# A change to a kernel

A Trainium2 kernel in raw Bass for eight cores. Each change is traced through the code before it is run; then its result is given, and at the end why.

## The inputs

From the reference program:

~~~python
kernel_name = 'mk_conv_attn_hybrid_d2_conv_nchw512_59d656'
~~~

The reference program's inputs, by name, type and shape, before any split over the cores:

~~~text
x: float32 [8, 512, 32, 32]
L0_conv_gn_w: float32 [512]
L0_conv_gn_b: float32 [512]
L0_conv_w_qkv: float32 [1536, 512]
L0_conv_b_qkv: float32 [1536]
L0_conv_w_proj: float32 [512, 512]
L0_conv_b_proj: float32 [512]
L1_attn_W_qkv: float32 [1536, 512]
L1_attn_b_qkv: float32 [1536]
L1_attn_W_out: float32 [512, 512]
L1_attn_b_out: float32 [512]
L1_ffn_qidx: int32 [512, 512]
L1_ffn_scales: float32 [4096]
L1_ffn_W: float32 [512, 512]
~~~

## The kernel

This version passes the check below. Parts that the changes do not touch are left out, as marked.

~~~python
from contextlib import ExitStack
import concourse.bass as bass
import numpy as np
from concourse import mybir
F32 = mybir.dt.float32
F32R = mybir.dt.float32r
I32 = mybir.dt.int32
ALU = mybir.AluOpType
ACT = mybir.ActivationFunctionType
AX_X = mybir.AxisListType.X
CORES = 8
P = 128
C, L = 512, 1024
CH = C // P
HEADS = 8
HD = C // HEADS
PAIRS = HEADS // 2
HALF = 512
# ... lines 19 to 21 left out
GN_EPS = 1e-5
# ... lines 23 to 32 left out
QK_ORDER = [("K", 0, 0), ("Q", 0, 0), ("Q", 0, 1), ("K", 0, 1)]
# ... lines 34 to 36 left out
PROLOGUE = QK_ORDER[:4]
# ... lines 38 to 43 left out
for _n, _tile in enumerate(QK_ORDER[7:]):
# ... lines 45 to 51 left out
BANK_USERS = list(zip(PROLOGUE, (0, 1, 2, 3)))
# ... lines 53 to 92 left out
    if k < NF4_THIN_UNIT:
        at = 2 * (k - NF4_FIRST_UNIT)
        return range(at, at + 2)
    at = NF4_EARLY + k - NF4_THIN_UNIT
    return range(at, min(at + 2, NF4_TOTAL)) if k % 2 == 0 else range(0)
def nf4_folds(k):
    if k <= NF4_THIN_UNIT:
        at = 2 * (k - NF4_FIRST_UNIT - 1) - 1
        return range(max(at, 0), max(at + 2, 0))
    if k == NF4_THIN_UNIT + 1:
        return range(NF4_EARLY - 1, NF4_EARLY + 1)
    at = NF4_EARLY + k - NF4_THIN_UNIT - 1
    return range(at, min(at + 1, NF4_TOTAL))
assert [n for k in range(UNITS) for n in nf4_steps(k)] == list(range(NF4_TOTAL))
assert [n for k in range(UNITS) for n in nf4_folds(k)] == list(range(NF4_TOTAL))
W_SUM = {k: (n // 3, n % 3 + 1) for n, k in enumerate((15, 17, 18, 22, 23, 25))}
W_CENTRE = {26: [(0, 0), (0, 1)], 27: [(0, 2), (0, 3)], 28: [(1, 0), (1, 1)], 29: [(1, 2), (1, 3)]}
W_HI = {29: (0,), 30: (1,), 31: (2, 3)}
WP_LO = {4 + c: c for c in range(CH)}
MAIN = ([("H", j) for j in range(8)] + [("K", n) for n in range(SC)] + [("V", n) for n in range(SC)]
        + [("WF", 0), ("WF", 1)] + [("M", p) for p in range(PAIRS)] + [("WF", 2), ("WF", 3)]
        + [("A", c) for c in range(CH)] + [("O", j) for j in range(8)] + [("Y", j) for j in range(8)])
MAIN_BANK = {t: n % 4 for n, t in enumerate(MAIN)}
# ... lines 116 to 124 stand in the diff
    with ExitStack() as ctx:
        def sem(name):
            return ctx.enter_context(nc.semaphore(name))
        KB = 1024
        base = -(-nc.sbuf_base // 32) * 32
        room = nc.sbuf_usable_end - base
        def place(name, at, shape, dt=F32):
            size = int(np.prod(shape[1:])) * 4
            assert at * KB + size <= room, (name, at * KB + size, room)
            return nc.alloc_sbuf_tensor_at(name, shape, dt, offset=base + int(at * KB))
        xn = place("xn", 0, [P, 2, CH, L], F32R)
        xn_scaled = place("xn_scaled", 16, [P, CH, L])
        wkv = place("wkv", 0, [P, 2, CH, 2 * C], F32R)
        wf = place("wf", 0, [P, 2, CH, C], F32R)
        wo = place("wo", 16, [P, 2, CH, C], F32R)
        wqk = [place(f"wqk{i}", 32 + 8 * i, [P, 2, CH, 2 * P], F32R) for i in range(PAIRS)]
        wkv_raw = place("wkv_raw", 32, [P, CH, 2 * C])
        wq = place("wq", 32, [P, CH, C])
        wffn_raw = place("wffn_raw", 40, [P, CH, C])
        x_res = place("x_res", 48, [P, CH, L])
        v1 = place("v1", 48, [P, 4, HEADS, HD + 1])
        rstd_rows = [place("rstd_rows1", 57, [P, L]), place("rstd_rows2", 88, [P, L])]
        wv = place("wv", 64, [P, 2, CH, C], F32R)
        nf4_early = place("nf4_early", 32, [P, 2, C])
        nf4_w = place("nf4_w", 72, [P, CH, C])
        centred_t = [place("centred_t", 64, [P, CH, HALF]), place("centred_t1", 208, [P, CH, HALF])]
# ... lines 151 to 153 left out
        scaled = place("scaled", 80, [P, 4, HALF])
# ... lines 155 to 162 left out
        probs = [place(f"probs{n}", at, [P, 2, L]) for n, at in enumerate((144, 152, 208))]
        ke = place("ke", 144, [P, SC, C])
        a_mat = place("a_mat", 144, [P, 2, CH, C], F32R)
        x_in = place("x_in", 160, [P, CH, L])
# ... lines 167 to 182 left out
        total = place("total", 201, [P, HALF])
        w_total = [total, place("w_total1", 188, [P, HALF])]
        totals = [total, place("total1", 197, [P, HALF])]
        ob_parts = place("ob_parts", 193, [P, C])
        gmat = place("gmat", 203, [P, P])
        warm = place("warm", 192.5, [P, P])
# ... lines 189 to 195 left out
        bias0 = small("bias0", [P, 5, CH])
        BQ, BK, BP, GW, GB = range(5)
# ... lines 198 to 200 left out
        neg_half = small("neg_half", [P, CH])
# ... lines 202 to 207 left out
        st = small("st", [P, CH, 2, 6])
        mv = small("mv", [P, CH, 2])
        (g_mean, dev, dev2, spread, g_var, g_rstd, g_scale, g_tmp, g_shift, wl_sum, wl_mean, wq_sum, wq_mean, k_max,
         k_inv, m_bias, ob) = (small(n, [P, CH]) for n in (
             "g_mean", "dev", "dev2", "spread", "g_var", "g_rstd", "g_scale", "g_tmp", "g_shift", "wl_sum", "wl_mean",
             "wq_sum", "wq_mean", "k_max", "k_inv", "m_bias", "ob"))
        var_eps = small("var_eps", [P, 4, 4])
        rstd = small("rstd", [P, 4, 4])
        vec_split = place("vec_split", small_at[0], [P, 2, 4], F32R)
        s_ps = [ctx.enter_context(nc.psum_tensor(f"scores{h}", [P, L], F32)) for h in range(2)]
        pv_ps = ctx.enter_context(nc.psum_tensor("pv_ps", [P, L], F32))
        fill_ps = [ctx.enter_context(nc.psum_tensor(f"fill{i}", [P, HALF], F32)) for i in range(2)]
        tile_ps = [fill_ps[0][:, :], fill_ps[1][:, :], pv_ps[:, 0:HALF], pv_ps[:, HALF:L]]
        main_ps = [fill_ps[0][:, :], fill_ps[1][:, :], s_ps[0][:, 0:HALF], s_ps[0][:, HALF:L]]
        rows_ps = s_ps[1][:, 0:HALF]
        last_ps = [main_ps[MAIN_BANK["Y", 7]][:, 0:HALF // 2], rows_ps[:, 0:HALF // 2]]
        var_ps = s_ps[1][:, HALF:HALF + 16].rearrange("p (j n) -> p j n", n=4)
        vec_ps = s_ps[1][:, HALF + 16:HALF + 32].rearrange("p (j n) -> p j n", n=4)
        ctx_ps = pv_ps[:, 0:PAIRS * (HD + 1)].rearrange("p (a n) -> p a n", n=HD + 1)
        kmax_ps = pv_ps[:, HALF:L]
        rstd_ps = [rows_ps, rows_ps, pv_ps[:, 0:HALF], pv_ps[:, HALF:L]]
        const_loaded, x_loaded, qk_loaded = sem("const_loaded"), [sem(f"x_loaded{i}") for i in range(CH)], [
            sem(f"qk_loaded{i}") for i in range(PAIRS)]
        k0_loaded = sem("k0_loaded")
        wv_loaded, bv0_loaded, wp_loaded, const1_loaded = (sem(n) for n in (
            "wv_loaded", "bv0_loaded", "wp_loaded", "const1_loaded"))
        nf4_q_loaded, nf4_scale_loaded, wkv_loaded, rows1_loaded = (sem(n) for n in (
# ... lines 235 to 241 stand in the diff
            "wqk_hi", "wqk_split", "wv_hi", "wv_split", "wp_hi", "wp_split"))
        ready = {k: sem(f"{k}_tile_ready") for k in ("QK", "V", "W")}
        evacuated = {k: sem(f"{k}_tile_evacuated") for k in ("QK", "V", "W")}
        qk_tile_hi = sem("qk_tile_hi")
        scores_ready, max_ready, exp_done = ([sem(f"{n}{h}") for h in range(2)] for n in (
            "scores_ready", "max_ready", "exp_done"))
        max_joined, shift_ready, weight_ready, sums_weighed, sum_ready, factor_ready = (sem(n) for n in (
            "max_joined", "shift_ready", "weight_ready", "sums_weighed", "sum_ready", "factor_ready"))
        inv_ready, vs_ready, pv_done, a_raw, a_hi, a_done = (sem(n) for n in (
            "inv_ready", "vs_ready", "pv_done", "a_raw", "a_hi", "a_done"))
        a_last = sem("a_last")
        nf4_lined, nf4_folded, nf4_scaled, nf4_zero_set = (sem(n) for n in ("nf4_lined", "nf4_folded", "nf4_scaled", "nf4_zero_set"))
        w_summed, wkv_hi, wkv_split = (sem(n) for n in ("w_summed", "wkv_hi", "wkv_split"))
        made = {k: sem(f"l1_{k}_made") for k in ("H", "K", "V", "WF", "M", "A", "O", "Y")}
        left = {k: sem(f"l1_{k}_left_psum") for k in ("H", "K", "V", "WF", "M", "A", "O", "Y")}
        t_hi, t_lo, t2_ready, t2_hi, t2_lo = (sem(n) for n in ("t_hi", "t_lo", "t2_ready", "t2_hi", "t2_lo"))
        ob_parted, total_ready, mean_ready, centred, squared, sq_total_ready = (sem(n) for n in (
            "ob_parted", "total_ready", "mean_ready", "centred", "squared", "sq_total_ready"))
        var_ready, eps_added, rstd_ready, diag_ready, rows_ready, rows_copied = (sem(n) for n in (
            "var_ready", "eps_added", "rstd_ready", "diag_ready", "rows_ready", "rows_copied"))
        max_taken, max_turned, k_max_ready, k_diag_ready, k_max_rows, k_shifted, k_exp = (sem(n) for n in (
            "max_taken", "max_turned", "k_max_ready", "k_diag_ready", "k_max_rows", "k_shifted", "k_exp"))
        ones_set, ctx_cleared, ctx_made, k_inv_ready, ctx_done = (sem(n) for n in (
            "ones_set", "ctx_cleared", "ctx_made", "k_inv_ready", "ctx_done"))
        wq_summed, wq_centred, wl_summed, wl_centred, wl_hi, wl_split, wffn_hi, wffn_split, wo_hi, wo_split = (
            sem(n) for n in ("wq_summed", "wq_centred", "wl_summed", "wl_centred", "wl_hi", "wl_split",
                             "wffn_hi", "wffn_split", "wo_hi", "wo_split"))
        pool_sum = [sem(f"pool_sum{i}") for i in range(2)]
        vec_hi, vec_lo, ones_made = sem("vec_hi"), sem("vec_lo"), sem("ones_made")
        wl_averaged, wq_averaged = sem("wl_averaged"), sem("wq_averaged")
        wf_hi, m_hi, a_mat_hi = sem("wf_hi"), sem("m_hi"), sem("a_mat_hi")
        mb_made, mb_left, ob_made, ob_ready, biased = (sem(n) for n in ("mb_made", "mb_left", "ob_made", "ob_ready", "biased"))
        scaled_ready, stored = sem("scaled_ready"), sem("stored")
        def cols(half):
            return slice(half * HALF, (half + 1) * HALF)
# ... lines 277 to 287 left out
        def _(sp):
            for i in range(2):
                sp.dma_start(x_in[:, i, :], x[i, :, :]).then_inc(x_loaded[i], 16)
            sp.dma_start(gmat[:, :], group_mean).then_inc(const_loaded, 16)
            sp.dma_start(bias0[:, :, :], vectors0).then_inc(const_loaded, 16)
            sp.dma_start(raw_qk[:, 0, 1, :, :], w_qk[0, 1, :, :, :]).then_inc(k0_loaded, 16)
            for i in range(2, CH):
                sp.dma_start(x_in[:, i, :], x[i, :, :]).then_inc(x_loaded[i], 16)
# ... lines 296 to 323 left out
            for j in range(8):
                o, half = j % CH, j // CH
                for n, part in enumerate(LAST_PARTS if j == 7 else [slice(0, HALF)]):
# ... lines 327 to 330 left out
        def _(pe):
# ... lines 332 to 341 left out
            def steps_of(chunks, passes=ALL_PASSES):
                return [len(SPLITS) * c + n for c in chunks for n in passes]
            def fill_tile(t, chunks, passes=ALL_PASSES):
                bank = tile_ps[BANK[t]]
                if 0 in chunks and 0 in passes and (before := bank_user_before(t)):
                    pe.wait_ge(*left_bank(before))
                steps = steps_of(chunks, passes)
                def input_ready(c, half):
                    if t in PROLOGUE:
# ... lines 351 to 370 left out
                if CH - 1 in chunks and 2 in passes:
                    mm.then_inc(ready[tile_count(t)[0]], 1)
            def row_pair(tiles, turn):
# ... lines 374 to 379 left out
                for at, (c, a, m) in enumerate(steps):
                    for h in range(2):
                        t = tiles[h ^ turn]
                        rows = slice(HD * h, HD * (h + 1))
# ... lines 384 to 387 left out
            def scores(k):
# ... lines 389 to 391 left out
                for half in range(2):
# ... lines 393 to 396 left out
                    for n, (a, m) in enumerate(SPLITS):
                        for h in range(2):
                            rows = slice(HD * h, HD * (h + 1))
                            mm = pe.matmul(s_ps[half][:, cols(h)], kk[rows, pair % 2, a, s * P:(s + 1) * P],
                                           qq[rows, pair % 2, m, cols(half)], start=(n == 0), stop=(n == len(SPLITS) - 1))
                    mm.then_inc(scores_ready[half], 1)
            def values(k):
# ... lines 404 to 408 left out
                    pe.wait_ge(vs_ready, 2 * k + half + 1)
                    for h in range(2):
                        mm = pe.matmul(tile_ps[bank][64 * h:64 * h + 64, :], vs[:, k % 2, half, h * HD:(h + 1) * HD],
                                       probs[k % DEEP][:, h, cols(half)], start=(s == 0), stop=(s == SC - 1))
                mm.then_inc(pv_done, 1)
            def main_bank(t):
                n = MAIN.index(t)
                if n >= 4:
                    kind, j = MAIN[n - 4]
                    pe.wait_ge(scaled_ready if kind == "Y" else left[kind], j + 1)
                return main_ps[MAIN_BANK[t]]
            def projection(j, chunks):
                o, half = j % CH, j // CH
                if 0 in chunks:
                    if j < 2:
                        last = [t for t, bank in BANK_USERS if bank == j][-1]
                        pe.wait_ge(*left_bank(last))
                    elif j < 4:
                        pe.wait_ge(exp_done[0], 2 * UNITS)
                    main_bank(("H", j))
                    pe.wait_ge(wp_split, CH)
                mm = split_product(main_ps[MAIN_BANK["H", j]], lambda a, c: wp[:, a, c, o * P:(o + 1) * P],
                                   lambda m, c: a_sb[:, m, c, cols(half)], [3 * c + n for c in chunks for n in range(3)],
# ... lines 432 to 474 stand in the diff
            prologue(three, 2, 2)
            prologue(three[:2], 3, 2)
            for c in range(2, CH):
                for n in range(2):
                    prologue([last], c, n)
            prologue(three[2:], 3, 2)
            for c in range(2, CH):
                prologue([last], c, 2)
            for duo in range(DUOS):
                first, second = FILL.get(duo, ([], []))
                scores(2 * duo)
                for t in first:
                    if t == ("V", 0):
                        fill_tile(t, WHOLE, (0, 1))
                        fill_tile(t, WHOLE, (2,))
                    elif duo in ROW_PAIRS:
                        row_pair(ROW_PAIRS[duo], 0)
                    elif duo - 1 in ROW_PAIRS:
                        row_pair(ROW_PAIRS[duo - 1], 1)
                    else:
                        fill_tile(t, WHOLE)
                for j, chunks in EARLY_H.get(duo, ()):
                    projection(j, chunks)
# ... lines 498 to 500 left out
                if duo > 0:
                    values(2 * duo - 1)
                values(2 * duo)
# ... lines 504 to 531 left out
            def tokens_product(kind, n, chunks):
                bank = main_bank((kind, n)) if 0 in chunks else main_ps[MAIN_BANK[kind, n]]
# ... lines 534 to 537 left out
                mm = split_product(bank, lambda a, c: t_split[:, a, c, n * P:(n + 1) * P], lambda m, c: wkv[:, m, c, at:at + C],
                                   steps_of(chunks))
                if CH - 1 in chunks:
# ... lines 541 to 557 left out
            def context_matrices(g):
                upper, lower = slice(0, HD), slice(HD, P)
# ... lines 560 to 586 left out
            def attention_out(j, chunks):
                o, half = j % CH, j // CH
                bank = main_bank(("O", j)) if 0 in chunks else main_ps[MAIN_BANK["O", j]]
                mm = split_product(bank, lambda a, c: a_mat[:, a, c, o * P:(o + 1) * P], lambda m, c: t_split[:, m, c, cols(half)],
                                   steps_of(chunks), (lambda c: pe.wait_ge(left["A"], c + 1)) if j == 0 else None)
                if CH - 1 in chunks:
                    mm.then_inc(made["O"], 1)
            def ffn_out(j, chunks):
                o, half = j % CH, j // CH
                bank = main_bank(("Y", j)) if 0 in chunks else main_ps[MAIN_BANK["Y", j]]
                if j == 0:
                    pe.wait_ge(left["WF"], CH)
                if j < 7:
                    mm = split_product(bank, lambda a, c: wf[:, a, c, o * P:(o + 1) * P], lambda m, c: t2_split[:, m, c, cols(half)],
                                       steps_of(chunks), lambda c: pe.wait_ge(t2_lo, CH * half + c + 1))
                    if CH - 1 in chunks:
                        mm.then_inc(made["Y"], 1)
                else:
                    pe.wait_ge(centred, CH * 4)
                    for ps, part in zip(last_ps, LAST_PARTS):
# ... lines 607 to 610 left out
            values(UNITS - 1)
# ... lines 612 to 675 left out
        def _(act):
# ... lines 677 to 686 left out
            def qk_tile(t):
# ... lines 688 to 693 left out
                add = bias0[:, BK, pair:pair + 1] if kind == "K" else bq_scaled[:, pair:pair + 1]
                nc.scalar.activation(qk_side[kind][:, pair % 2, HI, cols(half)], ps, ACT.Identity, bias=add).then_inc(qk_tile_hi, 1)
            def attention_hi(pair):
                act.wait_ge(pv_done, SC * (pair + 1))
                if pair == 0:
                    act.wait_ge(wp_split, CH)
                    act.wait_ge(qk_split, 2 * PAIRS)
                if pair < PAIRS - 1:
                    for half in range(2):
                        nc.scalar.activation(a_whole[:, pair, cols(half)], tile_ps[pv_banks(pair)[half]], ACT.Copy).then_inc(a_raw, 1)
                else:
                    for half in range(2):
                        nc.scalar.activation(a_sb[:, HI, pair, cols(half)], pv_ps[:, cols(half)], ACT.Copy).then_inc(a_hi, 1)
            def attention_hi_of_raw(pair):
                if pair == 2:
                    act.wait_ge(nf4_lined, NF4_TOTAL)
                for half in range(2):
                    act.wait_ge(a_raw, 2 * pair + half + 1)
                    nc.scalar.activation(a_sb[:, HI, pair, cols(half)], a_whole[:, pair, cols(half)], ACT.Copy).then_inc(a_hi, 1)
            def normalised(c, dst, half):
                return nc.scalar.activation(dst, x_in[:, c, cols(half)], ACT.Identity, scale=g_scale[:, c:c + 1], bias=g_shift[:, c:c + 1])
            def wv_high(c):
                act.wait_ge(wv_loaded, 16)
                nc.scalar.activation(wv[:, HI, c:c + 2, :], raw_v[:, c:c + 2, :], ACT.Copy).then_inc(wv_hi, 2)
            def xn_high(n):
                normalised(n // 2, xn[:, HI, n // 2, cols(n % 2)], n % 2).then_inc(xn_hi, 1)
# ... lines 720 to 732 stand in the diff
            wv_high(0)
            act.wait_ge(const_made, 2)
            for t in PROLOGUE[:3]:
                qk_tile(t)
            wv_high(2)
            qk_tile(PROLOGUE[3])
            def exponentials(k, half, h):
                act.wait_ge(max_ready[half], maxima_until(k, h) + 1)
                if k >= DEEP:
                    act.wait_ge(pv_done, k - DEEP + 1)
                at = k % DEEP
                nc.scalar.activation(probs[at][:, h, cols(half)], s_ps[half][:, cols(h)], ACT.Exp, bias=neg_max[:, at, half, h:h + 1],
                                     accum_out=row_sum[:, at, half, h:h + 1]).then_inc(exp_done[half], 1)
            def half_weights(k):
                act.wait_ge(shift_ready, k + 1)
                at = k % DEEP
                nc.scalar.activation(half_weight[:, at, :, :], max_shift[:, at, :, :], ACT.Exp).then_inc(weight_ready, 1)
            for k in range(UNITS):
                exponentials(k, 0, 0)
                exponentials(k, 0, 1)
                exponentials(k, 1, 0)
                exponentials(k, 1, 1)
                half_weights(k)
# ... lines 756 to 776 left out
            def square(job, chunks=WHOLE):
                for c in chunks:
# ... lines 779 to 839 left out
        def _(dve):
            def split_qk_weight(pair, n):
# ... lines 842 to 844 left out
                at = slice(n * P, (n + 1) * P)
                hi, lo, raw = wqk[pair][:, HI, :, at].bitcast(F32), wqk[pair][:, LO, :, at], raw_qk[:, pair, n, :, :]
                nc.vector.scalar_tensor_tensor(out=lo, in0=raw, scalar=(Q_SCALE, 1.0)[n], in1=hi, op0=ALU.mult,
                                               op1=ALU.subtract).then_inc(qk_split, 1)
# ... lines 849 to 851 left out
            def qk_tile(t):
# ... lines 853 to 856 left out
                add = bias0[:, BK, pair:pair + 1] if kind == "K" else bq_scaled[:, pair:pair + 1]
                nc.vector.scalar_tensor_tensor(out=side[:, pair % 2, LO, cols(half)], in0=ps, scalar=add,
                                               in1=side[:, pair % 2, HI, cols(half)].bitcast(F32), op0=ALU.add, op1=ALU.subtract)\
                    .then_inc(evacuated["QK"], 1)
            def v_tile(t):
# ... lines 862 to 866 left out
                nc.vector.tensor_tensor(v_sb[:, s, :], tile_ps[BANK[t]], bv0_rows[:, :], ALU.add)\
# ... lines 868 to 874 left out
            def maximum(k, half):
                dve.wait_ge(scores_ready[half], k + 1)
                if k in HEAD_BY_HEAD:
                    for h in range(2):
                        nc.vector.tensor_reduce(neg_max[:, k % DEEP, half, h:h + 1], s_ps[half][:, cols(h)], AX_X, ALU.max, negate=True)\
                            .then_inc(max_ready[half], 1)
                    return
                nc.vector.tensor_reduce(neg_max[:, k % DEEP, half, :], s_ps[half][:, :].rearrange("p (h n) -> p h n", h=2), AX_X,
# ... lines 883 to 891 left out
            def nf4_fold(step):
# ... lines 893 to 897 left out
                if j == PIECES - 1:
                    dve.wait_ge(nf4_folded, step)
                    if c == 0:
                        dve.wait_ge(ready["V"], SC)
                    nc.vector.scalar_tensor_tensor(out=nf4_w[:, c, :], in0=table, scalar=0.0, in1=upper, op0=ALU.min, op1=ALU.add)\
                        .then_inc(nf4_folded, 1)
                    return
                first, part = NF4_LINES[j + 1]
                line = upper if j == 0 else nf4_line[:, NF4_SLOT[j + 1], :]
                dve.wait_ge(nf4_lined, PIECES * c + j + 2)
                if part == "B":
                    if j > 0:
                        dve.wait_ge(nf4_folded, step - 1)
                    before = nf4_zero[:, 0:1].to_broadcast([P, C]) if j == 0 else upper
                    ins = nc.vector.scalar_tensor_tensor(out=upper, in0=line, scalar=NF4[first], in1=before, op0=ALU.add, op1=ALU.max)
                else:
                    if j > 1:
                        dve.wait_ge(nf4_folded, step - 1)
                    ins = nc.vector.scalar_tensor_tensor(out=table, in0=line, scalar=NF4[first], in1=table, op0=ALU.add, op1=ALU.min)
                ins.then_inc(nf4_folded, 1)
            def w_centre(half, c):
                dve.wait_ge(ready["W"], half + 1)
                part = wkv_raw[:, c, cols(half)]
                nc.vector.tensor_tensor(part, part, tile_ps[BANK["W", half]], ALU.subtract)\
                    .then_inc(evacuated["W"], 1)
            nc.vector.memset(warm[:, :], 0.0).then_inc(warm_set, 1)
# ... lines 924 to 961 stand in the diff
                c, half = n // 2, n % 2
                if n in SCALED_BY_ACT:
                    dve.wait_ge(x_scaled_act, SCALED_BY_ACT.index(n) + 1)
                else:
                    dve.wait_ge(x_scaled, SCALED_BY_DVE.index(n) + 1)
                dve.wait_ge(xn_hi, n + 1)
# ... lines 968 to 987 stand in the diff
            xn_whole(5)
            xn_low(4)
            xn_whole(6)
            xn_low(5)
            xn_low(6)
            xn_low(7)
            evacuate(PROLOGUE)
            for k in range(UNITS):
                duo, place = k // 2, k % 2
                maximum(k, 0)
                if place == 1:
                    reciprocal_sum(k - 1)
                maximum(k, 1)
                joint_maximum(k)
                if place == 0 and k > 0:
                    reciprocal_sum(k - 1)
                if place == 1:
                    evacuate(tiles_of("QK", duo, 0))
                evacuate(tiles_of("V", duo, place))
                for step in nf4_folds(k):
                    nf4_fold(step)
                for half, c in W_CENTRE.get(k, ()):
# ... lines 1010 to 1014 left out
            for c in range(CH):
                dve.wait_ge(wkv_hi, c + 1)
                nc.vector.tensor_tensor(wkv[:, LO, c, :], wkv_raw[:, c, :], wkv[:, HI, c, :].bitcast(F32), ALU.subtract)\
                    .then_inc(wkv_split, 1)
            for half in range(2):
                dve.wait_ge(a_hi, 2 * (PAIRS - 1) + half + 1)
                dve.wait_ge(ready["W"], 2)
                nc.vector.tensor_tensor(a_sb[:, LO, PAIRS - 1, cols(half)], pv_ps[:, cols(half)],
                                        a_sb[:, HI, PAIRS - 1, cols(half)].bitcast(F32), ALU.subtract).then_inc(a_last, 1)
            def token(j):
# ... lines 1025 to 1027 left out
                nc.vector.scalar_tensor_tensor(out=tok[:, o, cols(half)], in0=main_ps[MAIN_BANK["H", j]],
                                               scalar=bias0[:, BP, o:o + 1], in1=x_res[:, o, cols(half)],
                                               op0=ALU.add, op1=ALU.add).then_inc(left["H"], 1)
            def token_lo(j):
                o, half = j % CH, j // CH
                dve.wait_ge(t_hi, j + 1)
                nc.vector.tensor_tensor(t_split[:, LO, o, cols(half)], tok[:, o, cols(half)],
                                        t_split[:, HI, o, cols(half)].bitcast(F32), ALU.subtract).then_inc(t_lo, 1)
            def centre(job):
# ... lines 1037 to 1039 left out
                for c in range(CH):
                    nc.vector.tensor_tensor(centred_t[job % 2][:, c, :], tok[:, c, cols(job % 2)], rows_ps, ALU.subtract)\
                        .then_inc(centred, 1)
            def add_eps(job):
                dve.wait_ge(var_ready, job + 1)
                nc.vector.tensor_scalar(var_eps[:, job, :], var_ps[:, job, :], LN_EPS, None, ALU.add).then_inc(eps_added, 1)
            def identity_times(vec, n):
                nc.vector.tensor_copy(vec_split[:, HI, :], vec).then_inc(vec_hi, 1)
                dve.wait_ge(vec_hi, n + 1)
                nc.vector.tensor_tensor(vec_split[:, LO, :], vec, vec_split[:, HI, :].bitcast(F32), ALU.subtract).then_inc(vec_lo, 1)
                dve.wait_ge(vec_lo, n + 1)
                return nc.vector.tensor_tensor(diag[:, :, :, :].rearrange("p s a n -> p (s a) n"),
                                               cst[:, IDENT, :].unsqueeze(1).to_broadcast([P, 8, P]),
                                               vec_split[:, :, :].bitcast(F32).rearrange("p s a -> p (s a)").unsqueeze(2)
                                               .to_broadcast([P, 8, P]), ALU.mult)
# ... lines 1055 to 1061 left out
            def keys(n):
# ... lines 1063 to 1066 left out
                nc.vector.scalar_tensor_tensor(out=ke[:, n, :], in0=main_ps[MAIN_BANK["K", n]], scalar=rstd[:, n // 4, n % 4:n % 4 + 1],
                                               in1=bk_rows[:, :], op0=ALU.mult, op1=ALU.add).then_inc(left["K"], 1)
# ... lines 1069 to 1074 left out
            def vals(n):
# ... lines 1076 to 1080 left out
                nc.vector.scalar_tensor_tensor(out=v1[:, n % 4, :, 0:HD],
# ... lines 1082 to 1084 left out
                                               op0=ALU.mult, op1=ALU.add).then_inc(left["V"], 1)
            def shift_keys(n):
                dve.wait_ge(k_max_rows, 1)
                nc.vector.tensor_tensor(ke[:, n, :], ke[:, n, :], kmax_ps, ALU.subtract).then_inc(k_shifted, 1)
            def matrix_lo(kind, n, dst, signal):
                dve.wait_ge(signal, n + 1)
                nc.vector.tensor_tensor(dst[:, LO, n, :], main_ps[MAIN_BANK[kind, n]], dst[:, HI, n, :].bitcast(F32),
                                        ALU.subtract).then_inc(left[kind], 1)
# ... lines 1093 to 1123 left out
            nc.vector.tensor_scalar(wl_mean[:, :], wl_sum[:, :], 1.0 / C, None, ALU.mult).then_inc(wl_averaged, 1)
            dve.wait_ge(wl_averaged, 1)
            for c in range(CH):
                nc.vector.tensor_scalar(nf4_w[:, c, :], nf4_w[:, c, :], wl_mean[:, c:c + 1], None, ALU.subtract).then_inc(wl_centred, 1)
# ... lines 1128 to 1145 left out
            nc.vector.tensor_scalar(wq_mean[:, :], wq_sum[:, :], 1.0 / C, None, ALU.mult).then_inc(wq_averaged, 1)
            vals(6)
            dve.wait_ge(wq_averaged, 1)
            for c in range(CH):
                nc.vector.tensor_scalar(wq[:, c, :], wq[:, c, :], wq_mean[:, c:c + 1], None, ALU.subtract).then_inc(wq_centred, 1)
# ... lines 1151 to 1155 left out
            for h in range(2):
                rows = slice(64 * h, 64 * h + 64)
                ins = nc.vector.tensor_tensor(ctx_sb[rows, :, rows], ctx_ps[rows, :, 0:HD],
                                              k_inv[rows, :].unsqueeze(2).to_broadcast([64, PAIRS, HD]), ALU.mult)
            ins.then_inc(ctx_done, 1)
# ... lines 1161 to 1168 left out
            for p in range(PAIRS):
                if p == 0:
                    ins = nc.vector.tensor_scalar(ob_parts[:, :], wo_raw[:, 0, :], m_bias[:, 0:1], None, ALU.mult)
                else:
                    dve.wait_ge(ob_parted, p)
                    ins = nc.vector.scalar_tensor_tensor(out=ob_parts[:, :], in0=wo_raw[:, p, :], scalar=m_bias[:, p:p + 1],
                                                         in1=ob_parts[:, :], op0=ALU.mult, op1=ALU.add)
                ins.then_inc(ob_parted, 1)
# ... lines 1177 to 1180 left out
            nc.vector.tensor_tensor(ob[:, :], vec_ps[:, 1, :], bias1[:, BO1, :], ALU.add).then_inc(ob_ready, 1)
            dve.wait_ge(ob_ready, 1)
            for o in range(CH):
                nc.vector.tensor_scalar(tok[:, o, :], tok[:, o, :], ob[:, o:o + 1], None, ALU.add).then_inc(biased, 1)
            for c in range(1, CH):
                matrix_lo("A", c, a_mat, a_mat_hi)
            def token2(j):
# ... lines 1188 to 1192 left out
                nc.vector.tensor_tensor(scaled[:, j % 4, :], main_ps[MAIN_BANK["O", j]], rstd_rows[0][:, cols(half)], ALU.mult)\
# ... lines 1194 to 1197 left out
                nc.vector.tensor_tensor(part, scaled[:, j % 4, :], part, ALU.add).then_inc(t2_ready, 1)
            def token2_lo(j):
                o, half = j % CH, j // CH
                dve.wait_ge(t2_hi, j + 1)
                nc.vector.tensor_tensor(t2_split[:, LO, o, cols(half)], tok[:, o, cols(half)],
                                        t2_split[:, HI, o, cols(half)].bitcast(F32), ALU.subtract).then_inc(t2_lo, 1)
            def result(j):
# ... lines 1205 to 1210 left out
                parts = list(zip(last_ps, LAST_PARTS)) if j == 7 else [(main_ps[MAIN_BANK["Y", j]], slice(0, HALF))]
                for n, (ps, part) in enumerate(parts):
                    dve.wait_ge(made["Y"], j + n + 1)
                    nc.vector.tensor_tensor(scaled[:, j % 4, part], ps, rstd_rows[1][:, cols(half)][:, part],
                                            ALU.mult).then_inc(scaled_ready, 1)
                    dve.wait_ge(scaled_ready, j + n + 1)
                    tokens = tok[:, o, cols(half)][:, part]
                    nc.vector.tensor_tensor(tokens, scaled[:, j % 4, part], tokens, ALU.add).then_inc(left["Y"], 1)
# ... lines 1219 to 1225 left out
            token2_lo(3)
            token2(4)
            centre(2)
            token2(5)
            token2_lo(4)
            token2(6)
            token2_lo(5)
            token2(7)
            token2_lo(6)
            token2_lo(7)
            add_eps(2)
            rstd_diagonal(2)
            centre(3)
            result(0)
            result(1)
            result(2)
            add_eps(3)
            result(3)
            rstd_diagonal(3)
            for j in range(4, 8):
                result(j)
        @block.gpsimd
        def _(pool):
# ... lines 1249 to 1260 stand in the diff
            pool.wait_ge(xn_lo, 8)
            for c in range(CH):
                pool.wait_ge(wv_hi, c + 1)
                nc.gpsimd.tensor_tensor(wv[:, LO, c, :], raw_v[:, c, :], wv[:, HI, c, :].bitcast(F32), ALU.subtract)\
                    .then_inc(wv_split, 1)
            def attention_lo(pair, half):
                pool.wait_ge(a_hi, 2 * pair + half + 1)
                nc.gpsimd.tensor_tensor(a_sb[:, LO, pair, cols(half)], a_whole[:, pair, cols(half)],
                                        a_sb[:, HI, pair, cols(half)].bitcast(F32), ALU.subtract).then_inc(a_done, 1)
            def nf4_line_of(step):
                c, j = step // PIECES, step % PIECES
                first, slope = NF4_LINES[j][0], NF4_SLOPE[j]
                if NF4_LINES[j] == (6, "A"):
                    first = 7
                if step == 0:
                    pool.wait_ge(nf4_q_loaded, 16)
                    pool.wait_ge(ready["QK"], 4)
                elif step == NF4_EARLY:
                    pool.wait_ge(ready["V"], SC)
                if j == 1 and c > 1:
                    pool.wait_ge(nf4_folded, PIECES * (c - 1))
                elif 2 <= j <= 4 and c > 0:
                    pool.wait_ge(nf4_folded, PIECES * (c - 1) + j + 3)
# ... lines 1284 to 1287 left out
                nc.gpsimd.tensor_scalar(dst, nf4_q[:, c, :], -float(first), slope, ALU.add, ALU.mult).then_inc(nf4_lined, 1)
            def shifts(k):
                pool.wait_ge(max_joined, k + 1)
                at = k % DEEP
                nc.gpsimd.tensor_tensor(max_shift[:, at, :, :], joint_max[:, at, :].unsqueeze(1).to_broadcast([P, 2, 2]),
                                        neg_max[:, at, :, :], ALU.subtract).then_inc(shift_ready, 1)
            def joined_sums(k):
# ... lines 1295 to 1298 left out
                nc.gpsimd.tensor_tensor(weighed_sum[:, at, :, :], half_weight[:, at, :, :], row_sum[:, at, :, :], ALU.mult)\
                    .then_inc(sums_weighed, 1)
                pool.wait_ge(sums_weighed, k + 1)
                nc.gpsimd.tensor_tensor(sum_both[:, at, :], weighed_sum[:, at, 0, :], weighed_sum[:, at, 1, :], ALU.add)\
                    .then_inc(sum_ready, 1)
            def scaled_values(k):
                pair, s, at = k // SC, k % SC, k % DEEP
                pool.wait_ge(inv_ready, k + 1)
                nc.gpsimd.tensor_tensor(factor[:, at, :, :], half_weight[:, at, :, :],
                                        inv_sum[:, at, :].unsqueeze(1).to_broadcast([P, 2, 2]), ALU.mult).then_inc(factor_ready, 1)
# ... lines 1309 to 1313 left out
                for half in range(2):
                    nc.gpsimd.tensor_tensor(vs[:, k % 2, half, :].rearrange("p (h d) -> p h d", h=2),
                                            v_sb[:, s, pair * P:(pair + 1) * P].rearrange("p (h d) -> p h d", h=2),
                                            factor[:, at, half, :].unsqueeze(2).to_broadcast([P, 2, HD]), ALU.mult).then_inc(vs_ready, 1)
            def w_sum(half, c):
# ... lines 1319 to 1326 left out
                nc.gpsimd.tensor_tensor(w_total[half][:, :], wkv_raw[:, 0, cols(half)] if c == 1 else w_total[half][:, :],
                                        wkv_raw[:, c, cols(half)], ALU.add).then_inc(w_summed, 1)
            for k in range(UNITS):
# ... lines 1330 to 1349 left out
                if k in WP_LO:
                    c = WP_LO[k]
                    pool.wait_ge(wp_hi, 1)
                    nc.gpsimd.tensor_tensor(wp[:, LO, c, :], raw_p[:, c, :], wp[:, HI, c, :].bitcast(F32), ALU.subtract)\
# ... lines 1354 to 1358 left out
            def add_chunk(job, squares, c):
# ... lines 1360 to 1375 left out
                nc.gpsimd.tensor_tensor(buffer[:, :], part[0] if c == 1 else buffer[:, :], part[1], ALU.add).then_inc(done, 1)
# ... lines 1377 to 1394 left out
            for c in range(CH):
                blocks = nf4_w[:, c, :].rearrange("p (k n) -> p k n", n=NF4_BLOCK)
                nc.gpsimd.tensor_tensor(blocks, blocks, nf4_scale[:, c, :].unsqueeze(2).to_broadcast([P, C // NF4_BLOCK, NF4_BLOCK]),
                                        ALU.mult).then_inc(nf4_scaled, 1)
            def weight_lo(dst, raw, hi_made, split):
                pool.wait_ge(hi_made, 1)
                for c in range(CH):
                    nc.gpsimd.tensor_tensor(dst[:, LO, c, :], raw[:, c, :], dst[:, HI, c, :].bitcast(F32), ALU.subtract).then_inc(split, 1)
# ... lines 1403 to 1454 left out
~~~

## The check

Each version is built for the chip and then run in the instruction-level simulator with its race detector on. The run must end, and the outputs must be finite and agree with the reference within bounds. A version can fail by a data race, a semaphore race, a deadlock, NaN or inf, wrong values, a read of memory that it has not written, or a refusal by the build. The simulator fills memory that was never written with NaN and refuses most reads of bytes that still belong to an earlier tile. The race detector takes semaphore waits and drains, with what follows from them, as order. Queue order serves between TensorE's matmuls and transposes, except in the row-tile case below; on another engine it does not order a compute instruction's write after an earlier compute instruction's read, whatever the distance. It also counts as data races, when nothing orders them, two engines on one PSUM bank and 32-partition quadrant, reads included; two matmuls from different row tiles of one tiling mode into one bank and quadrant; and two Pool instructions in which different Q7 cores both read or both write the same 16 partitions, the cores being counted from each operand's start partition. A wait on an engine's compute instruction covers its earlier compute instructions. Most reads of SBUF or PSUM bytes last written under another tensor's name are refused, padding included.

## Change 1, to the kernel above

~~~diff
--- before.py
+++ after.py
@@ -116,9 +116,11 @@
 WO_HEADS = (0, 2, 3, 1, 4, 6, 7, 5)
 DEEP = 3
 LAST_PARTS = (slice(0, HALF // 2), slice(HALF // 2, HALF))
-WARM_UP = (3, 2, 6)
-SCALED_BY_ACT = (1, 2, 3, 7)
-SCALED_BY_DVE = (0, 4, 5, 6)
+WARM_UP = (3, 2, 2)
+BRIDGE = 5
+SCALED_BY_ACT = (0, 1, 2, 3, 7)
+SCALED_BY_DVE = (4, 5, 6)
+CHAINS = ((0,), (1,), (2, 3))
 GN_STEPS = 9
 def program(nc, x, w_qk, w_v, w_proj, b_v0, vectors0, group_mean,
             w_kv, w_q, w_out, w_ffn, qidx, scales, b_k1, b_v1, vectors1, consts, out):
@@ -235,7 +237,8 @@
             "nf4_q_loaded", "nf4_scale_loaded", "wkv_loaded", "rows1_loaded"))
         res_loaded = [sem(f"res_loaded{i}") for i in range(CH)]
         wq_loaded, wffn_loaded, wo_loaded = sem("wq_loaded"), sem("wffn_loaded"), sem("wo_loaded")
-        const_made, stats_done, gn_chain, gn_tile = sem("const_made"), sem("stats_done"), sem("gn_chain"), sem("gn_tile")
+        const_made, stats_done, gn_tile = sem("const_made"), sem("stats_done"), sem("gn_tile")
+        gn_chain = [sem(f"gn_chain{g}") for g in range(len(CHAINS))]
         gn_power, x_scaled, x_scaled_act, xn_hi = sem("gn_power"), sem("x_scaled"), sem("x_scaled_act"), sem("xn_hi")
         xn_lo, warm_set = sem("xn_lo"), sem("warm_set")
         qk_hi, qk_split, wv_hi, wv_split, wp_hi, wp_split = (sem(n) for n in (
@@ -432,43 +435,46 @@
                                    lambda c: pe.wait_ge(a_done, 2 * c + half + 1) if c < CH - 1 else pe.wait_ge(a_last, half + 1))
                 if CH - 1 in chunks:
                     mm.then_inc(made["H"], 1)
-            def warm_up(count):
+            def warm_up(count, at=HALF):
                 for _ in range(count):
-                    pe.matmul(pv_ps[:, HALF:HALF + P], warm[:, :], warm[:, :], start=True, stop=True)
+                    pe.matmul(pv_ps[:, at:at + P], warm[:, :], warm[:, :], start=True, stop=True)
             def group_tile(g, column, values):
-                pe.wait_ge(gn_chain, GN_STEPS * g + (1, 5)[column])
-                pe.matmul(s_ps[column][:, 2 * g:2 * g + 2], gmat[:, :], values, start=True, stop=True).then_inc(gn_tile, 1)
+                pe.wait_ge(gn_chain[g], (1, 5)[column])
+                pe.matmul(s_ps[column][:, CHAINS[g][0]:CHAINS[g][-1] + 1], gmat[:, :], values, start=True, stop=True).then_inc(gn_tile, 1)
             def group_means(g):
-                group_tile(g, 0, mv[:, 2 * g:2 * g + 2, 0])
+                group_tile(g, 0, mv[:, CHAINS[g][0]:CHAINS[g][-1] + 1, 0])
             def group_spreads(g):
-                group_tile(g, 1, spread[:, 2 * g:2 * g + 2])
+                group_tile(g, 1, spread[:, CHAINS[g][0]:CHAINS[g][-1] + 1])
             three, last = PROLOGUE[:3], PROLOGUE[3]
             def prologue(tiles, c, n):
                 for t in tiles:
                     fill_tile(t, [c], (n,))
             pe.wait_ge(warm_set, 1)
-            pe.wait_ge(x_loaded[1], 16)
+            pe.wait_ge(x_loaded[0], 16)
             warm_up(WARM_UP[0])
             pe.wait_ge(const_loaded, 32)
             group_means(0)
             warm_up(WARM_UP[1])
             group_spreads(0)
             warm_up(WARM_UP[2])
-            for n in range(2):
-                prologue(three[:1], 0, n)
-                prologue([last], 0, n)
-            for n in range(2):
-                prologue(three[:1], 1, n)
             group_means(1)
-            for n in range(2):
-                prologue([last], 1, n)
+            group_spreads(1)
+            for t in (three[0], last):
+                for n in range(2):
+                    prologue([t], 0, n)
+            warm_up(BRIDGE, 0)
+            for t in (three[0], last):
+                for n in range(2):
+                    prologue([t], 1, n)
+            group_means(2)
             for c in range(2):
                 prologue(three[1:], c, 0)
-            group_spreads(1)
+            prologue([three[0], last], 0, 2)
+            group_spreads(2)
             for c in range(2):
                 prologue(three[1:], c, 1)
-            for c in range(2):
-                prologue(PROLOGUE, c, 2)
+            prologue(three[1:], 0, 2)
+            prologue(PROLOGUE, 1, 2)
             for c in range(2, CH):
                 for n in range(2):
                     prologue(three, c, n)
@@ -720,13 +726,18 @@
             def xn_whole(n):
                 normalised(n // 2, xn_scaled[:, n // 2, cols(n % 2)], n % 2).then_inc(x_scaled_act, 1)
             qk_weight_high(0, 1)
-            act.wait_ge(gn_chain, GN_STEPS)
-            for n in range(4):
+            act.wait_ge(gn_chain[0], GN_STEPS)
+            for n in range(2):
+                xn_high(n)
+            for n in range(2):
+                xn_whole(n)
+            act.wait_ge(gn_chain[1], GN_STEPS)
+            for n in range(2, 4):
                 xn_high(n)
             qk_weight_high(0, 0)
-            for n in range(1, 4):
+            for n in range(2, 4):
                 xn_whole(n)
-            act.wait_ge(gn_chain, 2 * GN_STEPS)
+            act.wait_ge(gn_chain[2], GN_STEPS)
             for n in range(4, 8):
                 xn_high(n)
             xn_whole(7)
@@ -924,38 +935,43 @@
             nc.vector.memset(neg_half[:, :], -0.5).then_inc(const_made, 1)
             nc.vector.memset(nf4_zero[:, :], 0.0).then_inc(nf4_zero_set, 1)
             def statistics(i):
+                half_statistics(i, 0)
+                half_statistics(i, 1)
+                aggregate(i)
+            def half_statistics(i, half):
                 dve.wait_ge(x_loaded[i], 16)
-                for half in range(2):
-                    nc.vector.bn_stats(st[:, i, half, :], x_in[:, i, cols(half)]).then_inc(stats_done, 1)
+                nc.vector.bn_stats(st[:, i, half, :], x_in[:, i, cols(half)]).then_inc(stats_done, 1)
+            def aggregate(i):
                 dve.wait_ge(stats_done, 2 * (i + 1))
                 ins = nc.vector.bn_aggr(mv[:, i, :], st[:, i, :, :])
-                if i % 2 == 1:
-                    ins.then_inc(gn_chain, 1)
+                for chain, chunks in zip(gn_chain, CHAINS):
+                    if chunks[-1] == i:
+                        ins.then_inc(chain, 1)
             def deviations(g):
-                at = slice(2 * g, 2 * g + 2)
+                at = slice(CHAINS[g][0], CHAINS[g][-1] + 1)
                 dve.wait_ge(gn_tile, 2 * g + 1)
-                nc.vector.tensor_tensor(dev[:, at], mv[:, at, 0], s_ps[0][:, at], ALU.subtract).then_inc(gn_chain, 1)
+                nc.vector.tensor_tensor(dev[:, at], mv[:, at, 0], s_ps[0][:, at], ALU.subtract).then_inc(gn_chain[g], 1)
                 dve.wait_ge(const_loaded, 32)
-                nc.vector.tensor_tensor(g_tmp[:, at], s_ps[0][:, at], bias0[:, GW, at], ALU.mult).then_inc(gn_chain, 1)
-                dve.wait_ge(gn_chain, GN_STEPS * g + 2)
-                nc.vector.tensor_tensor(dev2[:, at], dev[:, at], dev[:, at], ALU.mult).then_inc(gn_chain, 1)
-                dve.wait_ge(gn_chain, GN_STEPS * g + 4)
-                nc.vector.tensor_tensor(spread[:, at], dev2[:, at], mv[:, at, 1], ALU.add).then_inc(gn_chain, 1)
+                nc.vector.tensor_tensor(g_tmp[:, at], s_ps[0][:, at], bias0[:, GW, at], ALU.mult).then_inc(gn_chain[g], 1)
+                dve.wait_ge(gn_chain[g], 2)
+                nc.vector.tensor_tensor(dev2[:, at], dev[:, at], dev[:, at], ALU.mult).then_inc(gn_chain[g], 1)
+                dve.wait_ge(gn_chain[g], 4)
+                nc.vector.tensor_tensor(spread[:, at], dev2[:, at], mv[:, at, 1], ALU.add).then_inc(gn_chain[g], 1)
             def variances(g):
-                at = slice(2 * g, 2 * g + 2)
+                at = slice(CHAINS[g][0], CHAINS[g][-1] + 1)
                 dve.wait_ge(gn_tile, 2 * g + 2)
-                nc.vector.tensor_scalar(g_var[:, at], s_ps[1][:, at], GN_EPS, None, ALU.add).then_inc(gn_chain, 1)
+                nc.vector.tensor_scalar(g_var[:, at], s_ps[1][:, at], GN_EPS, None, ALU.add).then_inc(gn_chain[g], 1)
             def scale_and_shift(g):
-                at = slice(2 * g, 2 * g + 2)
+                at = slice(CHAINS[g][0], CHAINS[g][-1] + 1)
                 dve.wait_ge(gn_power, g + 1)
-                nc.vector.tensor_tensor(g_tmp[:, at], g_tmp[:, at], g_rstd[:, at], ALU.mult).then_inc(gn_chain, 1)
-                nc.vector.tensor_tensor(g_scale[:, at], g_rstd[:, at], bias0[:, GW, at], ALU.mult).then_inc(gn_chain, 1)
-                dve.wait_ge(gn_chain, GN_STEPS * g + 7)
-                nc.vector.tensor_tensor(g_shift[:, at], bias0[:, GB, at], g_tmp[:, at], ALU.subtract).then_inc(gn_chain, 1)
+                nc.vector.tensor_tensor(g_tmp[:, at], g_tmp[:, at], g_rstd[:, at], ALU.mult).then_inc(gn_chain[g], 1)
+                nc.vector.tensor_tensor(g_scale[:, at], g_rstd[:, at], bias0[:, GW, at], ALU.mult).then_inc(gn_chain[g], 1)
+                dve.wait_ge(gn_chain[g], 7)
+                nc.vector.tensor_tensor(g_shift[:, at], bias0[:, GB, at], g_tmp[:, at], ALU.subtract).then_inc(gn_chain[g], 1)
             def xn_whole(n):
                 c, half = n // 2, n % 2
                 if n == 4:
-                    dve.wait_ge(gn_chain, 2 * GN_STEPS)
+                    dve.wait_ge(gn_chain[2], GN_STEPS)
                 nc.vector.tensor_scalar(xn_scaled[:, c, cols(half)], x_in[:, c, cols(half)], g_scale[:, c:c + 1],
                                         g_shift[:, c:c + 1], ALU.mult, ALU.add).then_inc(x_scaled, 1)
             def xn_low(n):
@@ -968,20 +984,26 @@
                 nc.vector.tensor_tensor(xn[:, LO, c, cols(half)], xn_scaled[:, c, cols(half)], xn[:, HI, c, cols(half)].bitcast(F32),
                                         ALU.subtract).then_inc(xn_lo, 1)
             statistics(0)
-            statistics(1)
             deviations(0)
+            half_statistics(1, 0)
             nc.vector.tensor_scalar(bq_scaled[:, :], bias0[:, BQ, :], Q_SCALE, None, ALU.mult).then_inc(const_made, 1)
             variances(0)
+            half_statistics(1, 1)
+            aggregate(1)
             scale_and_shift(0)
-            statistics(2)
+            deviations(1)
+            half_statistics(2, 0)
+            variances(1)
+            half_statistics(2, 1)
+            aggregate(2)
+            scale_and_shift(1)
             statistics(3)
-            xn_whole(0)
-            deviations(1)
+            xn_low(0)
+            deviations(2)
             split_qk_weight(0, 0)
-            variances(1)
-            xn_low(0)
+            variances(2)
             xn_low(1)
-            scale_and_shift(1)
+            scale_and_shift(2)
             xn_low(2)
             xn_low(3)
             xn_whole(4)
@@ -1249,12 +1271,11 @@
             def power(dst, src):
                 return nc.gpsimd.tensor_tensor(dst, src, neg_half[:, :], ALU.pow)
             pool.wait_ge(const_made, 1)
-            for g in range(2):
-                pool.wait_ge(gn_chain, GN_STEPS * g + 6)
-                nc.gpsimd.tensor_tensor(g_rstd[:, 2 * g:2 * g + 2], g_var[:, 2 * g:2 * g + 2], neg_half[:, 0:2], ALU.pow)\
-                    .then_inc(gn_power, 1)
+            for g, chunks in enumerate(CHAINS):
+                at = slice(chunks[0], chunks[-1] + 1)
+                pool.wait_ge(gn_chain[g], 6)
+                nc.gpsimd.tensor_tensor(g_rstd[:, at], g_var[:, at], neg_half[:, 0:len(chunks)], ALU.pow).then_inc(gn_power, 1)
                 if g == 0:
-                    pool.wait_ge(gn_chain, GN_STEPS)
                     pool.wait_ge(qk_hi, 1)
                     nc.gpsimd.tensor_tensor(wqk[0][:, LO, :, P:2 * P], raw_qk[:, 0, 1, :, :],
                                             wqk[0][:, HI, :, P:2 * P].bitcast(F32), ALU.subtract).then_inc(qk_split, 1)
~~~

### Trace

1. The hunks, in diff order.
 - Constants: `WARM_UP = (3, 2, 2)`, `BRIDGE = 5`, `CHAINS = ((0,), (1,), (2, 3))`; xn pieces 0 and 1 are now scaled by ACT.
 - Semaphores: one `gn_chain` becomes three.
 - PE: `warm_up` gains a column; the group matmuls index by chain; the prologue is reordered around six group matmuls instead of four.
 - ACT: two extra chain gates, plus `xn_whole(0)`.
 - DVE: `statistics` is split; deviations, variances and scale/shift run per chain; the order of calls changes.
 - Pool: three `pow` instructions; one wait on `gn_chain` removed.

2. Do the chain counts reach `GN_STEPS = 9`? Chain 0 gets 1 from `aggregate(0)`, 2 from dev, 3 from g_tmp, 4 from dev2, 5 from spread, 6 from g_var, 7 and 8 from g_tmp and g_scale, 9 from g_shift. Chains 1 and 2 count the same way; for chain 2 only `aggregate(3)` matches `chunks[-1] == i`. The waits at 1, 5, 2, 4, 6, 7 and 9 name the intended increments. All come from DVE, so these counts are sound.

3. `stats_done`: chunk 0 gives 2, `half_statistics(1, 0)` 3, `(1, 1)` 4, chunk 2 gives 6, chunk 3 gives 8. `aggregate(i)` waits for 2, 4, 6, 8. They agree. `aggregate(2)` signals nothing, but `aggregate(3)` follows it on DVE, and a wait on an engine's compute instruction covers its earlier compute instructions, so `mv[:, 2:4, 0]` is written for `group_means(2)`.

4. Can PE write the `s_ps[0]` bank while DVE reads it? `group_means(1)` waits for `gn_chain[1] >= 1`, from `aggregate(1)`, behind `deviations(0)`. `group_means(2)` waits on `aggregate(3)`, behind `deviations(1)`. For `s_ps[1]`, `group_spreads(1)` waits for count 5 in `deviations(1)`, behind `variances(0)`, and `group_spreads(2)` waits for count 5 in `deviations(2)`, behind `variances(1)`. No bank conflict there.

5. Does the bridge damage a partial sum? `warm_up(BRIDGE, 0)` writes `pv_ps[:, 0:128]`, the bank of `tile_ps[2]`, whose user is `PROLOGUE[2]`, ("Q", 0, 1). That tile begins later, in `prologue(three[1:], 0, 0)`. By then `last` is open in `pv_ps[:, HALF:L]`, another bank. The Trainium skill's PSUM page says `first_mm` clears only the bank it writes, so the open sum survives.

6. Pool: `neg_half[:, 0:1]` against `g_var[:, 0:1]` matches in shape and is in SBUF. The removed `gn_chain` wait stood before the weight split, which still waits for `qk_hi`. The location of `raw_qk` is left out; the printed operands show no new writer. The pows wait for count 6 of each chain, and `gn_power` reaches 1, 2, 3 in order.

7. Are all prologue passes still issued? Tiles `three[0]` and `last`: (c0; 0,1), (c1; 0,1), (c0; 2), (c1; 2). Tiles `three[1:]`: (c0, c1; 0), (c0, c1; 1), (c0; 2), (c1; 2). Each appears once, starting with c0 pass 0. The order of waits is a separate matter.

8. Which pass needs the low part of xn? The `SPLITS` table and the body of `input_ready` are left out, so it is derived from the passing version. There PE issued passes 0 and 1 of `three[0]` and `last`, for c0 and c1, before `group_spreads(1)`. DVE issued `variances(1)`, which waits for `gn_tile >= 4` from that matmul, before `xn_low(0)`. Had pass 0 or 1 read xn LO, PE would have waited on DVE and DVE on PE. The three passes are HI by HI and the two mixed products, so xn LO is in pass 2. The Q tiles agree: their pass 1 came after `group_spreads(1)`, while `split_qk_weight(0, 0)` ran before `variances(1)`, which fits pass 1 as the weight LO pass.

9. Now the new order on PE: `group_means(2)`; `prologue(three[1:], c, 0)`; `prologue([three[0], last], 0, 2)`; then `group_spreads(2)`. Tile `three[0]` is ("K", 0, 0), half 0, and reads xn LO piece 0. Tile `last` is ("K", 0, 1), half 1, and reads piece n = 2*0 + 1 = 1, so it needs `xn_low(1)`, when `xn_lo` becomes 2.

10. The new order on DVE: `statistics(3)`, `xn_low(0)`, `deviations(2)`, `split_qk_weight(0, 0)`, `variances(2)`, `xn_low(1)`. `xn_low(0)` waits for `x_scaled_act >= 1` and `xn_hi >= 1`, both after `gn_chain[0] >= 9` on ACT, and completes: `xn_lo` = 1. `deviations(2)` waits for `gn_tile >= 5`, given by `group_means(2)`, and completes. `variances(2)` waits for `gn_tile >= 2*2 + 2 = 6`.

11. The sixth `gn_tile` increment belongs only to `group_spreads(2)`, which sits on PE behind pass 2 of `last` at c0. That pass needs piece 1, written by `xn_low(1)`, which sits on DVE behind `variances(2)`. Could another engine supply piece 1? The printed `xn[:, LO, ...]` write is in DVE's `xn_low`, and its `xn_lo` increment too; ACT writes HI and `xn_scaled`. Does PE pull the later matmul ahead? The Trainium skill's TensorE page says only LDWEIGHTS is pulled ahead and MATMULs stay in program order. The cycle closes: PE at `xn_lo` 2, DVE at `gn_tile` 6.

12. If the hidden `input_ready` did not wait on piece 1, pass 2 would read bytes not yet written, but the passing version needed that wait too, since `xn_low(1)` came after `variances(1)` and nothing else printed orders it before the pass. The wait is therefore taken to exist.

13. Elsewhere: ACT waits for chain 0, chain 1, then chain 2 at 9; the last never arrives once DVE stops. Chains 0 and 1 finish beforehand, since PE reaches `group_spreads(1)` before any xn tile.

14. Weighing: counts, banks, the bridge and the shapes hold. The PE/DVE cycle depends on program order alone, so it would occur on every schedule, before any output is stored. The remaining doubt is the left-out wait inside `fill_tile`. The forecast is a deadlock.

Verdict before the run: it deadlocks (chance of passing: 5 in 100).

### Result

The version deadlocked.

~~~text
DeadlockException: Deadlock detected!
simulate(): machine quiescent with 18 timeline(s) still parked — deadlock:
  Core 0: PE waits for DVE, DVE waits for PE.
  Core 0: PE is stuck at I-284 (Matmult, kernel.py:343): xn_lo (Sem135) is 1 and must be >= 2. DVE I-3125 (TensorTensor, kernel.py:984) would add 1, but comes 2 instructions after I-3122, where DVE is stuck; 6 more instructions would add to it.
~~~

## Trying a fix

Step 11 found it: PE stands at `xn_lo` 1, needing 2, in pass 2 of `last`; I-3125 is `xn_low(1)`, behind `variances(2)`, I-3122. `xn_low(1)` must precede `variances(2)`; this keeps PE's new order, where moving the pass would not.

~~~diff
--- before.py
+++ after.py
@@ -1002,6 +1002,6 @@
             deviations(2)
             split_qk_weight(0, 0)
+            xn_low(1)
             variances(2)
-            xn_low(1)
             scale_and_shift(2)
             xn_low(2)
~~~

`xn_low(1)` needs only `xn_hi` and `x_scaled_act` at 2, which ACT gives after `gn_chain[0]` reaches 9, so PE gets `xn_lo` 2 and issues `group_spreads(2)`. Pieces 2 and 3 are needed only after that matmul. No count or space changes, and the order of the `xn_lo` increments stays. The remaining risk is a race that the deadlock hid, such as in left-out waits. Chance of passing: 88 in 100.

The patched version passed the check.

The pass confirms that the cycle is gone and that no second fault showed; the patched version was not run on a chip. The patch cures the fault and keeps PE's new order. It gives up issuing `variances(2)` before `xn_low(1)`: the third chain's `g_var`, and Pool's `pow` after it, now also stand behind `xn_low(1)`. Pass 2 of `last` could instead follow `group_spreads(2)` on PE; no run printed here tests that.

## Why change 1 failed

The deciding rule comes from the code's waits plus the Trainium skill's TensorE page: matmuls start and complete in program order, and only LDWEIGHTS is pulled ahead. A matmul that signals another engine must therefore not stand behind one that needs work which that engine issues only after its wait for the signal. Before the change every pass 2 of the prologue came after `group_spreads(1)`, the last group matmul. A chip would hang on the same two waits (not run).

The trace in hindsight. The forecast was right, and steps 9 to 11 decided it. Step 1 miscounts two things that do not affect it: ACT had two `gn_chain` waits and now has three, so one gate is extra, not two, and of xn pieces 0 and 1 only piece 0 moved to ACT, since piece 1 was already in `SCALED_BY_ACT`. Steps 8 and 12 rested on the left-out `SPLITS` and body of `input_ready`, inferred from the passing order; the result settles that a wait on `xn_lo` >= 2 exists. That DVE stops at `gn_tile` 6 is supported by the position given, not by a named semaphore. Step 6 left the place of `raw_qk` open. The patched version keeps the bridge, the three chains and the bank use of steps 4 and 5, and it passed, which agrees with what those steps concluded.

To carry over. When matmuls are moved ahead of one whose increment another engine awaits, list every semaphore the moved ones need and check that its producer is not held behind that engine's wait, directly or through a third engine. The same check serves for any instructions on an in-order queue.
